# A change to a kernel

A Trainium2 kernel in raw Bass. Each change is traced through the code before it is run; then its result is given, and at the end why.

## The inputs

From the reference program:

~~~python
kernel_name = 'mk_xattn_ffn_d4_seqx_r8_e30cd0'
~~~

The reference program's inputs, by name, type and shape:

~~~text
x: float32 [4, 256, 128]
ctx_1024: float32 [4, 1601, 128]
mask_SxS2_fk1: float32 [256, 1601]
mask_1x1xSxS2_ik0: int32 [1, 1, 256, 1601]
L0_xattn_Wq: float32 [128, 128]
L0_xattn_bq: float32 [128]
L0_xattn_Wk: float32 [128, 128]
L0_xattn_bk: float32 [128]
L0_xattn_Wv: float32 [128, 128]
L0_xattn_bv: float32 [128]
L0_xattn_Wo: float32 [128, 128]
L0_xattn_bo: float32 [128]
L0_ffn_w_gate: float32 [512, 128]
L0_ffn_w_up: float32 [512, 128]
L0_ffn_w_down: float32 [128, 512]
L1_xattn_Wk: float32 [128, 128]
L1_xattn_Wv: float32 [128, 128]
L1_xattn_bv: float32 [128]
L1_xattn_Wq: float32 [128, 128]
L1_xattn_bq: float32 [128]
L1_xattn_Wo: float32 [128, 128]
L1_xattn_bo: float32 [128]
L1_ffn_ln1_w: float32 [128]
L1_ffn_ln1_b: float32 [128]
L1_ffn_w_qkv: float32 [128, 384]
L1_ffn_w_proj: float32 [128, 128]
L1_ffn_ln2_w: float32 [128]
L1_ffn_ln2_b: float32 [128]
L1_ffn_gate_w: float32 [128, 8]
L1_ffn_gate_b: float32 [8]
L1_ffn_w1: float32 [8, 128, 512]
L1_ffn_w2: float32 [8, 512, 128]
L2_xattn_w_q: float32 [128, 1024]
L2_xattn_w_k: float32 [128, 1024]
L2_xattn_w_v: float32 [128, 1024]
L2_xattn_w_o: float32 [1024, 128]
L2_ffn_clip_x: float32 [1]
L2_ffn_clip_down: float32 [1]
L2_ffn_w_gate: float32 [352, 128]
L2_ffn_w_up: float32 [352, 128]
L2_ffn_w_down: float32 [128, 352]
L3_xattn_Wq: float32 [128, 128]
L3_xattn_bq: float32 [128]
L3_xattn_Wk: float32 [128, 128]
L3_xattn_bk: float32 [128]
L3_xattn_Wv: float32 [128, 128]
L3_xattn_bv: float32 [128]
L3_xattn_Wo: float32 [128, 128]
L3_xattn_bo: float32 [128]
L3_ffn_U1: float32 [128, 32]
L3_ffn_V1: float32 [32, 512]
L3_ffn_b1: float32 [512]
L3_ffn_U2: float32 [512, 32]
L3_ffn_V2: float32 [32, 128]
L3_ffn_b2: float32 [128]
~~~

## The kernel

This version passes the check below. Parts that the changes do not touch are left out, as marked.

~~~python
from contextlib import ExitStack
import numpy as np
import concourse.bass as bass
from concourse import mybir
F32 = mybir.dt.float32
BF16 = mybir.dt.bfloat16
I32 = mybir.dt.int32
ALU = mybir.AluOpType
ACT = mybir.ActivationFunctionType
X = mybir.AxisListType.X
P = 128
D = 128
B, S, SC = 4, 256, 1601
TT = B * S // P
KT = (SC + P - 1) // P
SCP = KT * P
HEADS = 16
ROUND = 12582912.0
# ... lines 19 to 21 left out
FF0 = 512
FF2 = 352
FF2_CHUNKS = [(0, 128), (128, 128), (256, 96)]
EXPERTS, HID = 8, 512
VCOLS = 9
# ... lines 27 to 29 left out
def pipelined(eng, total, unroll, lag, step, peel=1):
    for v in range(min(peel, total // unroll)):
        for k in range(unroll):
            step(v, k)
    if total > unroll * peel:
        with eng.Fori(peel, total // unroll) as v:
            for k in range(unroll):
                step(v, k)
    for i in range(total, total + lag):
        step(i // unroll, i % unroll)
class Link:
    def __init__(self, eng, sem, per_step=0):
        self.eng, self.sem, self.per_step = eng, sem, per_step
        self.base, self.n = 0, 0
    def at(self, t):
        self.base, self.n = t * self.per_step, 0
    def __call__(self, ins):
        self.n += 1
        ins.then_inc(self.sem, 1)
        self.eng.wait_ge(self.sem, self.base + self.n)
class Core:
    def __init__(self, nc, ctx, inp):
        self.nc, self.ctx, self.inp = nc, ctx, inp
        self.sems = []
        self.x = self.sb(ctx, "x", [P, TT, D], F32)
        self.xn = self.sb(ctx, "xn", [P, TT, D], F32)
# ... lines 56 to 58 left out
        self.identb = self.sb(ctx, "identb", [P, P], BF16)
        self.ones = self.sb(ctx, "ones", [P, P], F32)
        self.eps = self.sb(ctx, "eps", [P, 1], F32)
        self.bank = [ctx.enter_context(nc.psum_tensor(f"bank{i}", [P, 512], F32)) for i in range(4)]
        self.wide = [ctx.enter_context(nc.psum_tensor(f"wide{i}", [P, 1024], F32)) for i in range(2)]
        self.bank += [w[:, 512 * i:512 * (i + 1)] for w in self.wide for i in range(2)]
    def sb(self, ctx, name, shape, dt):
        return ctx.enter_context(self.nc.sbuf_tensor(name, shape, dt))
    def sem(self, name):
        self.sems.append(self.nc.alloc_semaphore(name=name))
        return self.sems[-1]
    def end_layer(self):
        self.nc.clear_and_free_semaphores(self.sems)
        self.nc.all_engine_barrier()
        self.sems = []
# ... lines 74 to 89 left out
def layernorm_stage(core, name, src, dst, dstT=None, affine=None, loads=(), ahead=()):
    nc = core.nc
    loaded, affine_in = core.sem(name + "_loaded"), core.sem(name + "_affine_in")
    chain, dev_ready, dev_done = core.sem(name + "_chain"), core.sem(name + "_var"), core.sem(name + "_std")
    normed, turned, copied = core.sem(name + "_normed"), core.sem(name + "_turned"), core.sem(name + "_copied")
# ... lines 95 to 97 left out
    with ExitStack() as ctx:
# ... lines 99 to 145 left out
        def _(dve):
            link = Link(dve, chain)
# ... lines 148 to 176 left out
def split_project_stage(core, name, w, bias, scale, from_ctx, k_parts, q_stack, v_rows, clear, late_loads):
# ... lines 178 to 195 left out
    with ExitStack() as ctx:
# ... lines 197 to 205 left out
        def _(sp):
            if from_ctx:
                def load(v, k):
# ... lines 209 to 242 left out
        def _(pe):
# ... lines 244 to 246 left out
            def step(v, k):
                b = 2 * v + k
                first = isinstance(v, int) and b == 0
                src = ctxb[:, k, :] if from_ctx else core.xnT[:, :]
                if from_ctx:
                    pe.wait_ge(ctx_in[k], 16 * (v + 1))
                for c in range(n_ck):
                    if not (first and c < 2):
                        pe.wait_ge(k_evac, n_ck * b + c - 1)
                    pe.matmul(kbank[c % 2][:, 0:ck], w[:, 1, :], src[:, c * ck:(c + 1) * ck],
                              start=True, stop=True).then_inc(k_ready, 1)
                for g, (kt, m) in enumerate(groups):
                    if not (first and g < 2):
                        pe.wait_ge(v_evac, ng * b + g - 1)
                    for j in range(m):
                        ins = pe.matmul(vbank[g % 2][:, j * P:(j + 1) * P], src[:, (kt + j) * P:(kt + j + 1) * P],
                                        w[:, 2, :], start=True, stop=True)
                    ins.then_inc(v_ready, 1)
# ... lines 265 to 269 left out
        def _(act):
# ... lines 271 to 274 left out
            def step(v, k):
                b = 2 * v + k
                first = isinstance(v, int) and v == 0
                if not first:
                    act.wait_ge(part3, b - 1)
                for c in range(n_ck):
                    act.wait_ge(k_ready, n_ck * b + c + 1)
                    act.activation(kf[:, k, c * ck:(c + 1) * ck], kbank[c % 2][:, 0:ck], ACT.Identity,
                                   bias=bias[:, 1:2]).then_inc(k_evac, 1)
                act.wait_ge(k_evac, n_ck * (b + 1))
                if not first:
                    act.wait_ge(k_stored[k], 48 * v)
                act.activation(kp[:, k, 0, :], kf[:, k, :], ACT.Copy).then_inc(part1, 1)
                act.wait_ge(rest, b + 1)
                act.activation(kp[:, k, 1, :], kf[:, k, :], ACT.Copy).then_inc(part2, 1)
# ... lines 290 to 294 left out
        def _(dve):
# ... lines 296 to 305 left out
            dve.tensor_tensor(qp[:, 2, :], qf[:, :], qp[:, 1, :], ALU.subtract).then_inc(qpart3, 1)
            def step(v, k):
                b = 2 * v + k
                first = isinstance(v, int) and v == 0
                dve.wait_ge(part1, b + 1)
                dve.tensor_tensor(kf[:, k, :], kf[:, k, :], kp[:, k, 0, :], ALU.subtract).then_inc(rest, 1)
                for g, (kt, m) in enumerate(groups):
                    dve.wait_ge(v_ready, ng * b + g + 1)
                    if g == 0 and not first:
                        dve.wait_ge(v_stored[k], 16 * v)
                    out = vb[:, k, :, kt * VCOLS:(kt + m) * VCOLS].rearrange("p h (t d) -> p t h d", d=VCOLS)[:, :, :, 0:8]
                    src = vbank[g % 2][:, 0:m * P].rearrange("p (t h d) -> p t h d", t=m, h=HEADS)
                    for j in range(m):
                        ins = dve.tensor_copy(out[:, j], src[:, j])
                    ins.then_inc(v_evac, 1)
                dve.wait_ge(part2, b + 1)
                dve.wait_ge(rest, b + 1)
                dve.tensor_tensor(kp[:, k, 2, :], kf[:, k, :], kp[:, k, 1, :], ALU.subtract).then_inc(part3, 1)
            if nb == 1:
# ... lines 325 to 466 stand in the diff
    GROUPS = [(0, 1), (1, 3), (3, 7), (7, SLOTS)]
    sorted_in = nc.dram_tensor("moe_sorted_in", (SLOTS * P, D), F32, kind="Internal").ap()
    sorted_out = nc.dram_tensor("moe_sorted_out", (SLOTS * P, D), F32, kind="Internal").ap()
    gc = core.sem("moe_chain")
    names = ("logits_ready", "picked", "counted", "ranks_ready", "count_ready", "placed", "slots_ready", "scattered",
             "turned", "turned_in", "up_ready", "gelu_done", "down_ready", "drained", "stored", "summed", "blank", "filled")
    (logits_ready, picked, counted, ranks_ready, count_ready, placed, slots_ready, scattered, turned, turned_in, up_ready,
     gelu_done, down_ready, drained, stored, summed, blank, filled) = (core.sem("moe_" + s) for s in names)
# ... lines 475 to 478 left out
    with ExitStack() as ctx:
        sb = lambda n, shape, dt=F32: core.sb(ctx, "moe_" + n, shape, dt)
# ... lines 481 to 483 left out
        before, base, after = sb("before", [P, EXPERTS, EXPERTS]), sb("base", [P, EXPERTS]), sb("after", [P, EXPERTS])
        at, row, row_i = sb("at", [P, TT, EXPERTS]), sb("row", [P, TT]), sb("row_i", [P, TT], mybir.dt.uint32)
        passed, which = sb("passed", [P, SLOTS, EXPERTS]), sb("which", [P, SLOTS])
# ... lines 487 to 492 left out
        g_bank, up_bank, t_bank, d_bank = core.bank[0], core.bank[1:3], core.bank[3:5], core.bank[5:7]
# ... lines 494 to 583 left out
        def _(dve):
            link = Link(dve, gc)
# ... lines 586 to 636 left out
def ffn2_stage(core, w_gu, w_down, clips):
# ... lines 638 to 641 left out
     silu_done, gu_read, down_ready, scaled, out_turned, w_copied, xq_ready) = (core.sem("ffn2_" + s) for s in names)
    top_done = core.sem("ffn2_top_done")
    N = B * S
    NC = len(FF2_CHUNKS)
    with ExitStack() as ctx:
        sb = lambda n, shape, dt: core.sb(ctx, "ffn2_" + n, shape, dt)
        am = sb("am", [P, 2 * NC + 1], F32)
        inv = sb("inv", [P, 2 * NC + 1], F32)
        wr = sb("wr", [P, 2 * NC, D], F32)
# ... lines 651 to 655 left out
        xr = sb("xr", [P, N], F32)
        xq = sb("xq", [P, N], BF16)
# ... lines 658 to 660 left out
        sx = sb("sx", [P, 2], F32)
        rx = sb("rx", [P, 2], F32)
        fs = sb("fs", [P, 2 * NC + 1], F32)
        gs = sb("gs", [P, 2, 512], F32)
        h = sb("h", [P, NC, N], F32)
        hq = sb("hq", [P, NC, N], BF16)
# ... lines 667 to 669 left out
        tb = bank[0][:, :].bitcast(BF16)
# ... lines 671 to 777 left out
def ffn3_stage(core, u1, v1, b1, u2, v2, b2):
    nc = core.nc
    names = ("p_ready", "p_out", "h_ready", "gelu_done", "q_ready", "q_out", "o_ready", "biased", "added", "stored")
    p_ready, p_out, h_ready, gelu_done, q_ready, q_out, o_ready, biased, added, stored = (core.sem("ffn3_" + s) for s in names)
    NC = FF3 // P
    with ExitStack() as ctx:
        pT = core.sb(ctx, "ffn3_pT", [RANK, B * S], F32)
        hT = core.sb(ctx, "ffn3_hT", [P, 2, NC, 512], F32)
# ... lines 786 to 788 left out
        half = lambda c: slice(c * 512, (c + 1) * 512)
# ... lines 790 to 838 left out
def quad_attention_stage(core, name, acc, wot, load_operands, load_values, ks, qx, vs, mask, maskT):
    nc = core.nc
    UNITS, QUADS = B * HEADS, B * HEADS // 4
    RING, PRT, V_RING = 6, 6, 3
    TURN = 3
    half = (SC + 1) // 2
    PIECES = [(qt, at, min(half, SC - at)) for qt in range(2) for at in (0, half)]
    GROUPS = [(kt, min(2, KT - kt)) for kt in range(0, KT, 2)]
    NG = len(GROUPS)
    CHUNKS = [(0, 7), (7, KT)]
# ... lines 849 to 851 left out
     recip_done, normed, mixed, mixed_out, out_ready, added, setup) = (core.sem(f"{name}_{s}") for s in names)
    loaded = [core.sem(f"{name}_loaded{i}") for i in range(RING)]
    v_loaded = [core.sem(f"{name}_v_loaded{i}") for i in range(V_RING)]
    S_WIDE, BANKS, U_BANK = core.wide, core.bank[0:3], core.bank[3]
    LAST = UNITS + TURN + 4
    with ExitStack() as ctx:
# ... lines 858 to 899 left out
        def _(pe):
# ... lines 901 to 925 left out
            def turned_group(s, g):
# ... lines 927 to 934 left out
                for j in range(m):
                    at, keys = (kt + j) * P, min(P, SC - (kt + j) * P)
# ... lines 937 to 1013 left out
        def _(act):
# ... lines 1015 to 1028 left out
            for s in range(LAST):
                for g in range(NG):
# ... lines 1031 to 1037 left out
                    if g == 3 and pair_rows(s) is not None:
                        p = pair_rows(s)
                        at = 2 * p % RING
# ... lines 1041 to 1068 left out
        def _(dve):
            dve.memset(prT[:, :, KT - 1, :], 0.0).then_inc(setup, 1)
            dve.memset(U_BANK[:, 0:S], 0.0).then_inc(setup, 1)
            def maximum(s, n):
# ... lines 1073 to 1075 left out
                qt, at, w = PIECES[n]
# ... lines 1077 to 1086 left out
            def normalise(s):
# ... lines 1088 to 1091 left out
                dve.wait_ge(u_turned, q + 1)
                if q % 4 == 0 and q > 0:
                    dve.wait_ge(mixed, q // 4)
                dve.reciprocal(rtot[:, :, :], lanes[:, :, :, 8]).then_inc(recip_done, 1)
                dve.wait_ge(recip_done, q + 1)
                out = heads_out[:, :, q % 4 * 32:(q % 4 + 1) * 32].rearrange("p t (j d) -> p t j d", j=4)
                dve.tensor_tensor(out, lanes[:, :, :, 0:8], rtot[:, :, :].unsqueeze(3).broadcast_to([P, 2, 4, 8]),
                                  ALU.mult).then_inc(normed, 1)
            for s in range(LAST):
# ... lines 1101 to 1105 left out
                if batch_end(s) is not None:
                    b = batch_end(s)
                    tiles = acc[:, 2 * b:2 * b + 2, :]
                    dve.wait_ge(out_ready, b + 1)
# ... lines 1110 to 1116 stand in the diff
    half = (SC + 1) // 2
    PIECES = [(qt, at, min(half, SC - at)) for qt in range(2) for at in (0, half)]
    GROUPS = [[(qt, kt) for kt in range(g, g + 4)] for qt in range(2) for g in range(0, KT - 1, 4)] + [[(0, KT - 1), (1, KT - 1)]]
    NG = len(GROUPS)
# ... lines 1121 to 1131 stand in the diff
    def quad_chunk(s):
        q, i = (s - 5) // 4, (s - 5) % 4
        return (q, i) if s >= 5 and i < len(CHUNKS) and q < QUADS else None
    def quad_end(s):
        return quad_chunk(s) is not None and quad_chunk(s)[1] == len(CHUNKS) - 1
# ... lines 1137 to 1141 left out
    def present(s, item):
        return live(s, 1) if item[0] == "T" else batch_end(s) is not None
# ... lines 1144 to 1146 left out
    for u in range(UNITS):
# ... lines 1148 to 1157 left out
    with ExitStack() as ctx:
        sc = core.sb(ctx, name + "_sc", [P, 2, 2, KT * P], F32)
        prT = core.sb(ctx, name + "_prT", [P, PRT, KT, S], F32)
        mx = core.sb(ctx, name + "_mx", [P, 2, 2, 2], F32)
        nmx = core.sb(ctx, name + "_nmx", [P, 2, 2], F32)
        u_sb = core.sb(ctx, name + "_u", [P, S], F32)
# ... lines 1164 to 1169 stand in the diff
            for u in range(UNITS):
                b, h = u // HEADS, u % HEADS
                if u >= RING:
                    sp.wait_ge(scored, 4 * (u - RING) + 4)
                load_operands(sp, b, h, u % RING, loaded[u % RING])
                if u % 4 == 0:
                    q = u // 4
# ... lines 1177 to 1182 stand in the diff
                if at_slot[s, item] < 3:
                    return
                t, before = slots[at_slot[s, item] - 3]
                if before == "mix":
                    pe.wait_ge(mixed_out, batch_end(t) + 1)
                elif before == "out":
                    pe.wait_ge(added, batch_end(t) + 1)
                else:
                    wait_turned_out(pe, t - 1, int(before[1:]))
            def score_bank(s, n, i):
                if not live(s, 0):
                    return
                qt, at, w = PIECES[n]
                if i == 0:
                    if n == 0:
                        pe.wait_ge(loaded[s % RING], 64 * (s // RING + 1))
                    if 4 * s + n >= 2:
                        pe.wait_ge(drained, 4 * s + n - 1)
# ... lines 1201 to 1203 left out
                if i == 1:
                    ins.then_inc(scored, 1)
            def turn(s, g):
                if not live(s, 1):
                    return
                u = s - 1
                if g == 0:
                    pe.wait_ge(setup, 2)
# ... lines 1212 to 1217 left out
                                       core.ident[:, :])
                ins.then_inc(turned, 1)
            def values(s):
                if quad_chunk(s) is None:
# ... lines 1222 to 1227 stand in the diff
                        pe.wait_ge(normed, q)
                for g in groups:
                    wait_turned_out(pe, 4 * q + 3, g)
                for kt in range(first, last):
                    for j in range(4):
                        ins = pe.matmul(U_BANK[32 * j:32 * j + VCOLS, 0:S], vs[:, q % V_RING, j, kt * VCOLS:(kt + 1) * VCOLS],
# ... lines 1234 to 1236 left out
            def turn_u(s):
# ... lines 1238 to 1243 left out
                ins.then_inc(u_turned, 1)
# ... lines 1245 to 1296 left out
        def _(act):
            copy = lambda out, src: act.activation(out, src, ACT.Copy)
            def exponent(s, qt):
# ... lines 1300 to 1302 left out
                act.activation(sc[:, s % 2, qt, 0:SC], sc[:, s % 2, qt, 0:SC], ACT.Exp, bias=nmx[:, s % 2, qt:qt + 1],
                               scale=1.0).then_inc(exp_done, 1)
# ... lines 1305 to 1324 left out
        def _(dve):
            dve.memset(sc[:, :, :, SC:], 0.0).then_inc(setup, 1)
            dve.memset(U_BANK[:, 0:S], 0.0).then_inc(setup, 1)
            def maximum(s, n):
                if not live(s, 0):
                    return
                qt, at, w = PIECES[n]
# ... lines 1332 to 1334 left out
                dve.tensor_tensor_reduce(sc[:, s % 2, qt, at:at + w], S_WIDE[n % 2][:, 0:w], mask(qt, at, w), 1.0, LOWEST,
                                         ALU.add, ALU.max, mx[:, s % 2, qt, n % 2:n % 2 + 1]).then_inc(drained, 1)
                if n % 2 == 1:
                    dve.wait_ge(drained, 4 * s + n + 1)
                    if s >= 2:
                        dve.wait_ge(exp_done, 2 * (s - 2) + qt + 1)
                    dve.tensor_reduce(nmx[:, s % 2, qt:qt + 1], mx[:, s % 2, qt, :], X, ALU.max, negate=True).then_inc(max_ready, 1)
            def normalise(s):
# ... lines 1343 to 1346 left out
                dve.wait_ge(u_turned, q + 1)
                if q % 4 == 0 and q > 0:
                    dve.wait_ge(mixed, q // 4)
                dve.reciprocal(rtot[:, :, :], lanes[:, :, :, 8]).then_inc(recip_done, 1)
                dve.wait_ge(recip_done, q + 1)
                out = heads_out[:, :, q % 4 * 32:(q % 4 + 1) * 32].rearrange("p t (j d) -> p t j d", j=4)
                dve.tensor_tensor(out, lanes[:, :, :, 0:8], rtot[:, :, :].unsqueeze(3).broadcast_to([P, 2, 4, 8]),
                                  ALU.mult).then_inc(normed, 1)
# ... lines 1355 to 1360 stand in the diff
                maximum(s, 1)
                maximum(s, 2)
                copied(s, 4)
                if batch_end(s) is not None:
                    b = batch_end(s)
                    tiles = acc[:, 2 * b:2 * b + 2, :]
                    dve.wait_ge(out_ready, b + 1)
                    dve.tensor_tensor(tiles, tiles, bank_of(s, "out")[:, 0:S].rearrange("p (t d) -> p t d", t=2),
                                      ALU.add).then_inc(added, 1)
# ... lines 1370 to 1375 stand in the diff
    blocks = len(src)
    cols = src[0].shape[1]
    kts, n_ck = cols // P, cols // ck
# ... lines 1379 to 1388 left out
    with ExitStack() as ctx:
# ... lines 1390 to 1397 left out
        def part(n, j):
# ... lines 1399 to 1403 left out
        half = lambda t, c: t[:, c * 512:(c + 1) * 512]
# ... lines 1405 to 1479 left out
        def _(dve):
# ... lines 1481 to 1490 left out
            for i in range(blocks):
# ... lines 1492 to 1514 left out
                if i < len(mask_work):
                    for step in mask_work[i]:
                        step(dve).then_inc(masked, 1)
            done = sum(len(steps) for steps in mask_work)
            if done:
# ... lines 1520 to 1526 stand in the diff
    v_rows = nc.dram_tensor(name + "_v_rows", (B, P, HEADS, KT * VCOLS), F32, kind="Internal").ap()
    STACK, RING, V_RING, LAST_ROW = 72, 6 if replaced else 4, 3, MAX_ROW + 6
    half = (SC + 1) // 2
    with ExitStack() as ctx:
        sb = lambda n, shape, dt=F32: core.sb(ctx, f"{name}_{n}", shape, dt)
        w, wot, cols, bo = sb("w", [P, 3, D]), sb("wot", [P, D]), sb("cols", [P, 3]), sb("bo", [P, D])
        mask = sb("mask", [P, 2, SC])
        maskT = sb("maskT", [P, KT, S], BF16) if replaced else None
        k_words = sb("ks", [P, RING * half])
        q_words = sb("qx", [P, RING * S // 2])
        ks = k_words[:, :].bitcast(BF16).rearrange("p (s c) -> p s c", s=RING)
        qx = q_words[:, :].bitcast(BF16).rearrange("p (s c) -> p s c", s=RING)
        vs = sb("vs", [P, V_RING, 4, KT * VCOLS])
        mask_in = core.sem(name + "_mask_in")
        loads = [(w[:, :, :], inp[name + "_w"]), (wot[:, :], inp[name + "_wot"]), (cols[:, :], inp[name + "_cols"]),
                 (bo[:, :], inp[name + "_bo"].partition_broadcast(P))]
        with ExitStack() as inner:
# ... lines 1544 to 1563 left out
            def masking(out, given, at, size, first):
                def step(dve):
                    if first:
                        dve.wait_ge(mask_in, 16 * sum(sem is mask_in for _, _, sem in ahead))
                    return change(dve, out[:, at:at + size], given[:, at:at + size])
                return step
            mask_work = [[] for _ in range(B)]
            for out, given in whole:
                n = out.shape[1]
                size = (n + 2) // 3
                for i in range(1, B):
                    at = (i - 1) * size
                    mask_work[i].append(masking(out, given, at, min(size, n - at), out is whole[0][0] and i == 1))
            layernorm_stage(core, ln, core.x, core.xn, core.xnT, loads=loads, ahead=ahead)
            project_stage(core, name + "_proj", w, cols, 8.0 ** -0.5, [core.ctxT[:, b, :] for b in range(B)], src_in, SCP // 4,
                          lambda b: [(k_parts[b, :, i, :, :], i) for i in range(3)], lambda j, i: q_stack[:, j, i, :, :],
                          lambda b: v_rows[b, :, :, :], (cols[:, 2:3], wot[:, :], bo[:, :], acc), mask_work)
        def load(sp, b, h, k, sem):
            for j in range(3):
                sp.dma_start(ks[24 * j:24 * (j + 1), k, 0:SC],
                             k_parts[b, h, :, :, 0:SC].rearrange("i d c -> (i d) c")).then_inc(sem, 16)
            sp.dma_start(qx[0:STACK, k, :], q_stack[h, :, :, :, b * S:(b + 1) * S].rearrange("j i d c -> (j i d) c")).then_inc(sem, 16)
        def load_values(sp, b, h, k, sem):
            sp.dma_start(vs[:, k, :, :], v_rows[b, :, h:h + 4, :]).then_inc(sem, 16)
        tile = lambda qt, at, n: mask[:, qt, at:at + n]
        if replaced:
# ... lines 1590 to 1596 stand in the diff
    PER_BATCH, KTS = HEADS // 2, S // P
    STACK, ROWS_AT, TURN, PV, OUT = 72, 2, 3, 6, 7
    MIX, LAST = QUADS - B, PAIRS + B * 2 + 2
# ... lines 1600 to 1602 left out
    names = ("scored", "max_ready", "cut", "cut_done", "rows_ready", "rows_in", "turned", "exp_done", "pv_done",
             "u_out", "u_turned", "recip_done", "normed", "mixed", "mixed_out", "out_ready", "added", "setup")
    with ExitStack() as ctx:
        k_words = core.sb(ctx, name + "_ks", [P, HEADS * B * S // 2], F32)
        q_words = core.sb(ctx, name + "_qx", [P, HEADS * B * S // 2], F32)
        ks = k_words[:, :].bitcast(BF16).rearrange("p (h c) -> p h c", h=HEADS)
        qx = q_words[:, :].bitcast(BF16).rearrange("p (h c) -> p h c", h=HEADS)
        vs = core.sb(ctx, name + "_vs", [P, HEADS, B * KTS * VCOLS], F32)
        half = B * S // 2
        pads = [(words[STACK:MAX_ROW + 6, :].rearrange("p (h e c) -> p h e c", e=2, c=half)[:, :, e, :],
# ... lines 1613 to 1620 left out
        S_WIDE, W_BANK, U_BANK, R_BANK = core.wide, core.bank[0:2], core.bank[2], core.bank[3]
# ... lines 1622 to 1652 left out
        def _(pe):
            def scores(p):
# ... lines 1655 to 1659 left out
                for e in range(2):
                    for qt in range(2):
                        at = (2 * e + qt) * S
# ... lines 1663 to 1677 left out
            def turned_scores(p):
                b, h = place(p)
                pe.wait_ge(rows_in, p + 1)
                for e in range(2):
                    if p > 0:
                        pe.wait_ge(exp_done, 2 * (p - 1) + e + 1)
                    for kt in range(KTS):
                        at = b * S + kt * P
# ... lines 1686 to 1809 left out
def one_head_layer(core, name, acc, w, cols, bo, ctxn, ctxn_in):
    nc = core.nc
    TILES, TURN, PV, OUT, ADD = 2 * B, 3, 4, 5, 6
# ... lines 1813 to 1815 left out
    wqt, wk, wv, wot = (w[:, i, :] for i in range(4))
# ... lines 1817 to 1820 left out
     max_ready, exp_done, turned, pv_done, u_out, wo_done, recip_done, added) = (core.sem(f"{name}_{s}") for s in names)
    turned_out = [core.sem(f"{name}_turned_out{i}") for i in range(2)]
    s_bank, t_bank, u_bank, o_bank = core.bank[0:4], core.bank[4:6], core.bank[6], core.bank[7]
# ... lines 1824 to 1983 left out
def pair_layer(core, name, acc, wq, wk, wv, wo):
# ... lines 1985 to 1987 left out
    RING = core.bank[0:3]
    U_BANK, S_WIDE = core.bank[3], core.wide
# ... lines 1990 to 2009 left out
    PIECES = [(0, 1024), (1024, SC - 1024)]
    def score_count(s, p, h):
        return 4 * s + 2 * p + h + 1
    with ExitStack() as ctx:
# ... lines 2014 to 2031 left out
        def _(pe):
# ... lines 2033 to 2046 left out
            def scores(s, p):
# ... lines 2048 to 2051 left out
                at, width = PIECES[p]
# ... lines 2053 to 2154 left out
        def _(act):
            copy = lambda out, src: act.activation(out, src, ACT.Copy)
            for s in range(-2, STEPS + 2):
                for k in (0, 1, 2, 3, 4, 7, 8, 10):
                    take(act, copy, None, s, k, freed_by_act)
                if 0 <= s < STEPS:
                    act.wait_ge(max_ready, s + 1)
                    for h in range(2):
                        if h == 0 and s >= 4:
                            act.wait_ge(recip_done, s - 3)
                        act.activation(sc[:, s % 2, h, 0:SC], sc[:, s % 2, h, 0:SC], ACT.Exp, bias=nmx[:, s % 2, h:h + 1],
                                       scale=1.0, accum_out=tot[:, s % 4, h:h + 1]).then_inc(exp_done, 1)
        @block.vector
        def _(dve):
# ... lines 2169 to 2172 left out
            def drain(s, p):
                at, w = PIECES[p]
# ... lines 2175 to 2180 left out
            for s in range(-2, STEPS + 2):
# ... lines 2182 to 2188 left out
                if 2 <= s <= STEPS + 1:
# ... lines 2190 to 2196 left out
                    dve.scalar_tensor_tensor(tile, U_BANK[:, P:2 * P], rtot[:, t % 2, 0:1], tile, ALU.mult,
                                             ALU.add).then_inc(added, 1)
                    dve.wait_ge(added, 2 * t + 1)
                    dve.scalar_tensor_tensor(tile, RING[6 % 3][:, 0:P], rtot[:, t % 2, 1:2], tile, ALU.mult,
                                             ALU.add).then_inc(added, 1)
                if 0 <= s < STEPS:
                    drain(s, 1)
                    dve.wait_ge(drained, score_count(s, 1, 1))
                    dve.tensor_reduce(nmx[:, s % 2, :], mx[:, s % 2, :, :], X, ALU.max, negate=True).then_inc(max_ready, 1)
                take(dve, dve.tensor_copy, scaled, s, 9, freed_by_dve)
                take(dve, dve.tensor_copy, scaled, s, 11, freed_by_dve)
            dve.wait_ge(added, 2 * STEPS)
# ... lines 2209 to 2212 left out
        def _(dve):
            dve.memset(tile, 0.0).then_inc(done, 1)
            dve.wait_ge(done, 1)
def build(nc, inp):
# ... lines 2217 to 2228 stand in the diff
            w, cols, bo, ctxn = sb("a1_w", [P, 4, D]), sb("a1_cols", [P, 2]), sb("a1_bo", [P, D]), sb("a1_ctxn", [P, B, KT, D])
            ctxn_in = [core.sem(f"a1_ctxn_in{b}") for b in range(B)]
            layernorm_stage(core, "ln1a", core.x, core.xn, core.xnT, loads=[
                (w[:, :, :], inp["a1_w"]), (cols[:, :], inp["a1_cols"]), (bo[:, :], inp["a1_bo"].partition_broadcast(P))],
                ahead=[(ctxn[:, b, :, :], inp["ctxn"][:, b, :, :], ctxn_in[b]) for b in range(B)])
            one_head_layer(core, "a1", core.x, w, cols[:, :], bo[:, :], ctxn, ctxn_in)
        core.end_layer()
        with ExitStack() as ctx:
            sb = lambda n, shape, dt=F32: core.sb(ctx, n, shape, dt)
            y = sb("f1_y", [P, TT, D])
            layernorm_stage(core, "ln1f", core.x, y)
            with ExitStack() as inner:
                sbi = lambda n, shape, dt=F32: core.sb(inner, n, shape, dt)
                w, wot, zeros = sbi("m1_w", [P, 3, D]), sbi("m1_wot", [P, D]), sbi("m1_zeros", [P, 512])
                layernorm_stage(core, "ln1s", y, core.xn, core.xnT, affine=(inp["ln1_w"], inp["ln1_b"]), loads=[
# ... lines 2244 to 2248 left out
            w2s, w_in = sb("e1_w2", [P, EXPERTS * HID]), core.sem("e1_w_in")
# ... lines 2250 to 2257 left out
        with ExitStack() as ctx:
            sb = lambda n, shape, dt=F32: core.sb(ctx, n, shape, dt)
            wq, wk, wv = (sb("a2_" + n, [P, HEADS * 64]) for n in ("wq", "wk", "wv"))
# ... lines 2261 to 2333 left out
def kernel(**inputs):
# ... lines 2335 to 2338 left out
    inp = {n: nc.dram_tensor("in_" + n, a.shape, mybir.dt.from_np(a.dtype), kind="ExternalInput").ap()
           for n, a in arrays.items()}
    inp["out"] = nc.dram_tensor("out_x", (B * S, D), F32, kind="ExternalOutput").ap()
# ... lines 2342 to 2344 left out
~~~

## The check

Each version is built for the chip and then run in the instruction-level simulator with its race detector on. The run must end, and the outputs must be finite and agree with the reference within bounds. A version can fail by a data race, a semaphore race, a deadlock, NaN or inf, wrong values, a read of memory that it has not written, or a refusal by the build. The simulator fills memory that was never written with NaN and refuses most reads of bytes that still belong to an earlier tile.

## Change 1, to the kernel above

~~~diff
--- before.py
+++ after.py
@@ -325,142 +325,124 @@
                 step(0, 0)
             else:
                 pipelined(dve, nb, 2, 0, step)
-def ffn0_stage(core, w):
+def ffn0_stage(core, wq, mean):
     nc = core.nc
-    wc, xc, hc, fc, gc = (core.sem("ffn0_" + s) for s in ("w_chain", "x_chain", "h_chain", "f_chain", "g_chain"))
-    names = ("sums_ready", "x_quantized", "x_turned", "x_ready", "gu_ready", "silu_done", "h_quantized", "h_turned",
-             "h_ready", "down_ready", "added")
-    (sums_ready, x_quantized, x_turned, x_ready, gu_ready, silu_done, h_quantized, h_turned, h_ready, down_ready,
-     added) = (core.sem("ffn0_" + s) for s in names)
+    names = ("scale_chain", "rounded", "x_quantized", "x_turned", "x_ready", "scales", "gu_ready", "silu_done", "gu_read",
+             "h_chain", "h_rounded", "h_quantized", "h_turned", "h_ready", "down_ready", "added")
+    (scale_chain, rounded, x_quantized, x_turned, x_ready, scales, gu_ready, silu_done, gu_read, h_chain, h_rounded,
+     h_quantized, h_turned, h_ready, down_ready, added) = (core.sem("ffn0_" + s) for s in names)
+    TURN, DOWN = 2, 3
     with ExitStack() as ctx:
-        part = core.sb(ctx, "ffn0_part", [P, 3], F32)
-        mean = core.sb(ctx, "ffn0_mean", [P, 3], F32)
-        inv = core.sb(ctx, "ffn0_inv", [P, 3], F32)
-        wr = core.sb(ctx, "ffn0_wr", [P, 3, FF0], F32)
-        wq = core.sb(ctx, "ffn0_wq", [P, 3, FF0], BF16)
-        am = core.sb(ctx, "ffn0_am", [P, TT], F32)
-        sx = core.sb(ctx, "ffn0_sx", [P, TT], F32)
-        fgu = core.sb(ctx, "ffn0_fgu", [P, 2, TT], F32)
-        xr = core.sb(ctx, "ffn0_xr", [P, TT, D], F32)
-        xq = core.sb(ctx, "ffn0_xq", [P, TT, D], BF16)
-        xqT = core.sb(ctx, "ffn0_xqT", [P, B * S], BF16)
-        gs = core.sb(ctx, "ffn0_gs", [P, 2, FF0], F32)
-        hs = core.sb(ctx, "ffn0_hs", [P, 2, FF0], F32)
-        ham = core.sb(ctx, "ffn0_ham", [P, 2], F32)
-        hsc = core.sb(ctx, "ffn0_hsc", [P, 2], F32)
-        hf = core.sb(ctx, "ffn0_hf", [P, 2], F32)
-        hq = core.sb(ctx, "ffn0_hq", [P, 2, FF0], BF16)
-        hT = core.sb(ctx, "ffn0_hT", [P, 2, FF0], BF16)
+        sb = lambda n, shape, dt=F32: core.sb(ctx, "ffn0_" + n, shape, dt)
+        back = sb("back", [P, 1])
+        am, sx = sb("am", [P, TT]), sb("sx", [P, TT])
+        fgu, f_down = sb("fgu", [P, 2, TT]), sb("f_down", [P, 1])
+        xr, xq, xqT = sb("xr", [P, TT, D]), sb("xq", [P, TT, D], BF16), sb("xqT", [P, B * S], BF16)
+        gs, hs = sb("gs", [P, 2, FF0]), sb("hs", [P, 2, FF0])
+        ham, hsc, hf = sb("ham", [P, TT]), sb("hsc", [P, TT]), sb("hf", [P, TT])
+        hq, hT = sb("hq", [P, 2, FF0], BF16), sb("hT", [P, 2, FF0], BF16)
         block = ctx.enter_context(nc.Block())
         g_bank, u_bank, t_bank, d_bank = core.bank[0:2], core.bank[2:4], core.bank[4:6], core.bank[6:8]
         tb = [t_bank[i][:, :].bitcast(BF16) for i in range(2)]
-        def live(v, k, lag):
-            return not isinstance(v, int) or 0 <= 2 * v + k - lag < TT
-        def early(v, k, lag, n):
-            return isinstance(v, int) and 2 * v + k - lag < n
         @block.tensor
         def _(pe):
-            pe.wait_ge(wc, 1)
-            pe.matmul(g_bank[0][:, 0:3], core.ones[:, :], part[:, :], start=True, stop=True).then_inc(sums_ready, 1)
-            pe.wait_ge(x_quantized, 1)
-            for t in range(TT):
-                ins = pe.transpose(tb[t // 4][:, t % 4 * P:(t % 4 + 1) * P], xq[:, t, :], core.identb[:, :])
-            ins.then_inc(x_turned, 1)
-            pe.wait_ge(x_ready, 2)
-            def step(v, k):
-                t = 2 * v + k
-                if live(v, k, 0):
-                    if not early(v, k, 0, 2):
-                        pe.wait_ge(h_quantized, t - 1)
-                    pe.matmul(g_bank[k][:, :], xqT[:, bass.ts(t, P)], wq[:, 0, :], start=True, stop=True)
-                    pe.matmul(u_bank[k][:, :], xqT[:, bass.ts(t, P)], wq[:, 1, :], start=True, stop=True).then_inc(gu_ready, 1)
-                if live(v, k, 1):
-                    j = 1 - k
-                    pe.wait_ge(h_quantized, t)
-                    if not early(v, k, 1, 2):
-                        pe.wait_ge(h_ready, t - 2)
+            for half in range(2):
+                pe.wait_ge(x_quantized, half + 1)
+                for t in range(4 * half, 4 * half + 4):
+                    ins = pe.transpose(tb[half][:, t % 4 * P:(t % 4 + 1) * P], xq[:, t, :], core.identb[:, :])
+                ins.then_inc(x_turned, 1)
+            for s in range(TT + DOWN):
+                if s < TT:
+                    pe.wait_ge(x_ready, s // 4 + 1)
+                    if s >= 2:
+                        pe.wait_ge(gu_read, s - 1)
+                    pe.matmul(g_bank[s % 2][:, :], xqT[:, s * P:(s + 1) * P], wq[:, 0, :], start=True, stop=True)
+                    pe.matmul(u_bank[s % 2][:, :], xqT[:, s * P:(s + 1) * P], wq[:, 1, :], start=True, stop=True).then_inc(gu_ready, 1)
+                if 0 <= s - TURN < TT:
+                    t = s - TURN
+                    pe.wait_ge(h_quantized, t + 1)
+                    if t < 2:
+                        pe.wait_ge(x_ready, 2)
+                    else:
+                        pe.wait_ge(h_ready, t - 1)
                     for c in range(4):
-                        ins = pe.transpose(tb[j][:, c * P:(c + 1) * P], hq[:, j, c * P:(c + 1) * P], core.identb[:, :])
+                        ins = pe.transpose(tb[t % 2][:, c * P:(c + 1) * P], hq[:, t % 2, c * P:(c + 1) * P], core.identb[:, :])
                     ins.then_inc(h_turned, 1)
-                    pe.wait_ge(h_ready, t)
-                    if not early(v, k, 1, 2):
-                        pe.wait_ge(added, t - 2)
+                if s >= DOWN:
+                    t = s - DOWN
+                    pe.wait_ge(h_ready, t + 1)
+                    if t >= 2:
+                        pe.wait_ge(added, t - 1)
                     for c in range(4):
-                        ins = pe.matmul(d_bank[j][:, 0:D], hT[:, j, c * P:(c + 1) * P], wq[:, 2, c * P:(c + 1) * P],
+                        ins = pe.matmul(d_bank[t % 2][:, 0:D], hT[:, t % 2, c * P:(c + 1) * P], wq[:, 2, c * P:(c + 1) * P],
                                         start=(c == 0), stop=(c == 3))
                     ins.then_inc(down_ready, 1)
-            pipelined(pe, TT, 2, 1, step, peel=2)
         @block.scalar
         def _(act):
+            for half in range(2):
+                act.wait_ge(rounded, half + 1)
+                act.activation(xq[:, 4 * half:4 * half + 4, :], xr[:, 4 * half:4 * half + 4, :], ACT.Identity,
+                               bias=back[:, :]).then_inc(x_quantized, 1)
             act.wait_ge(x_turned, 1)
             act.activation(xqT[:, 0:512], tb[0][:, 0:512], ACT.Copy).then_inc(x_ready, 1)
-            act.wait_ge(fc, 3)
-            def step(v, k):
-                t = 2 * v + k
-                if live(v, k, 0):
-                    act.wait_ge(gu_ready, t + 1)
-                    if not early(v, k, 0, 2):
-                        act.wait_ge(h_quantized, t - 1)
-                    act.activation(gs[:, k, :], g_bank[k][:, :], ACT.Silu, scale=fgu[:, 0, bass.ts(t, 1)]).then_inc(silu_done, 1)
-                if live(v, k, 1):
-                    j = 1 - k
-                    act.wait_ge(h_turned, t)
-                    if not early(v, k, 1, 2):
-                        act.wait_ge(down_ready, t - 2)
-                    act.activation(hT[:, j, :], tb[j][:, 0:FF0], ACT.Copy).then_inc(h_ready, 1)
-            pipelined(act, TT, 2, 1, step, peel=2)
+            for s in range(TT + DOWN):
+                if s < TT:
+                    act.wait_ge(scales, 1)
+                    act.wait_ge(gu_ready, s + 1)
+                    if s >= 2:
+                        act.wait_ge(gu_read, s - 1)
+                    act.activation(gs[:, s % 2, :], g_bank[s % 2][:, :], ACT.Silu, scale=fgu[:, 0, s:s + 1]).then_inc(silu_done, 1)
+                if s >= DOWN:
+                    t = s - DOWN
+                    act.wait_ge(h_turned, t + 1)
+                    if t >= 2:
+                        act.wait_ge(down_ready, t - 1)
+                    act.activation(hT[:, t % 2, :], tb[t % 2][:, 0:FF0], ACT.Copy).then_inc(h_ready, 1)
+                if 0 <= s - 1 < TT:
+                    t = s - 1
+                    act.wait_ge(h_rounded, t + 1)
+                    if t >= 2:
+                        act.wait_ge(h_turned, t - 1)
+                    act.activation(hq[:, t % 2, :], hs[:, t % 2, :], ACT.Identity, bias=back[:, :]).then_inc(h_quantized, 1)
         @block.vector
         def _(dve):
-            wl, xl, fl = Link(dve, wc), Link(dve, xc), Link(dve, fc)
-            wl(dve.tensor_reduce(part[:, :], w[:, :, :], X, ALU.add, apply_absolute_value=True))
-            xl(dve.tensor_reduce(am[:, :], core.xn[:, :, :], X, ALU.max, apply_absolute_value=True))
-            xl(dve.tensor_scalar(am[:, :], am[:, :], 1e-5, None, ALU.max))
-            xl(dve.reciprocal(sx[:, :], am[:, :]))
-            xl(dve.tensor_scalar(sx[:, :], sx[:, :], 127.0, None, ALU.mult))
+            link = Link(dve, scale_chain)
+            dve.memset(back[:, :], -ROUND)
+            link(dve.tensor_reduce(am[:, :], core.xn[:, :, :], X, ALU.max, apply_absolute_value=True))
+            link(dve.tensor_scalar(am[:, :], am[:, :], 1e-5, 1.0 / 127.0, ALU.max, ALU.mult))
+            link(dve.reciprocal(sx[:, :], am[:, :]))
             for t in range(TT):
                 ins = dve.tensor_scalar(xr[:, t, :], core.xn[:, t, :], sx[:, t:t + 1], ROUND, ALU.mult, ALU.add)
-            xl(ins)
-            xl(dve.tensor_scalar(xr[:, :, :], xr[:, :, :], ROUND, 127.0, ALU.subtract, ALU.min))
-            dve.tensor_scalar(xq[:, :, :], xr[:, :, :], -128.0, None, ALU.max).then_inc(x_quantized, 1)
-            dve.wait_ge(sums_ready, 1)
-            wl(dve.tensor_scalar(mean[:, :], g_bank[0][:, 0:3], 1.0 / (FF0 * D), 1e-5, ALU.mult, ALU.max))
-            wl(dve.reciprocal(inv[:, :], mean[:, :]))
-            for i in range(3):
-                ins = dve.tensor_scalar(wr[:, i, :], w[:, i, :], inv[:, i:i + 1], ROUND, ALU.mult, ALU.add)
-            wl(ins)
-            wl(dve.tensor_scalar(wr[:, :, :], wr[:, :, :], ROUND, 1.0, ALU.subtract, ALU.min))
-            wl(dve.tensor_scalar(wq[:, :, :], wr[:, :, :], -1.0, None, ALU.max))
-            fl(dve.tensor_scalar(am[:, :], am[:, :], 1.0 / 127.0, None, ALU.mult))
+                if t % 4 == 3:
+                    ins.then_inc(rounded, 1)
+            dve.tensor_scalar(f_down[:, :], mean[:, 2:3], 1.0 / 127.0, None, ALU.mult)
             dve.tensor_scalar(fgu[:, 0, :], am[:, :], mean[:, 0:1], None, ALU.mult)
-            fl(dve.tensor_scalar(fgu[:, 1, :], am[:, :], mean[:, 1:2], None, ALU.mult))
-            fl(dve.tensor_scalar(mean[:, 2:3], mean[:, 2:3], 1.0 / 127.0, None, ALU.mult))
-            dve.wait_ge(x_turned, 1)
+            dve.tensor_scalar(fgu[:, 1, :], am[:, :], mean[:, 1:2], None, ALU.mult).then_inc(scales, 1)
+            dve.wait_ge(scales, 1)
+            dve.wait_ge(x_turned, 2)
             dve.tensor_copy(xqT[:, 512:1024], tb[1][:, 0:512]).then_inc(x_ready, 1)
-            hl = Link(dve, hc, 6)
-            def step(v, k):
-                t = 2 * v + k
-                if live(v, k, 0):
-                    hl.at(t)
-                    dve.wait_ge(silu_done, t + 1)
-                    hl(dve.scalar_tensor_tensor(hs[:, k, :], u_bank[k][:, :], fgu[:, 1, bass.ts(t, 1)], gs[:, k, :],
-                                                ALU.mult, ALU.mult))
-                    hl(dve.tensor_reduce(ham[:, k:k + 1], hs[:, k, :], X, ALU.max, apply_absolute_value=True))
-                    hl(dve.tensor_scalar(ham[:, k:k + 1], ham[:, k:k + 1], 1e-5, None, ALU.max))
-                    hl(dve.reciprocal(hsc[:, k:k + 1], ham[:, k:k + 1]))
-                    if not early(v, k, 0, 2):
-                        dve.wait_ge(added, t - 1)
-                    dve.tensor_scalar(hf[:, k:k + 1], ham[:, k:k + 1], mean[:, 2:3], None, ALU.mult)
-                    hl(dve.tensor_scalar(hsc[:, k:k + 1], hsc[:, k:k + 1], 127.0, None, ALU.mult))
-                    hl(dve.tensor_scalar(hs[:, k, :], hs[:, k, :], hsc[:, k:k + 1], ROUND, ALU.mult, ALU.add))
-                    if not early(v, k, 0, 2):
-                        dve.wait_ge(h_turned, t - 1)
-                    dve.tensor_scalar(hq[:, k, :], hs[:, k, :], ROUND, 127.0, ALU.subtract, ALU.min).then_inc(h_quantized, 1)
-                if live(v, k, 1):
-                    j = 1 - k
-                    dve.wait_ge(down_ready, t)
-                    tile = core.x[:, t - 1, :]
-                    dve.scalar_tensor_tensor(tile, d_bank[j][:, 0:D], hf[:, j:j + 1], tile, ALU.mult, ALU.add).then_inc(added, 1)
-            pipelined(dve, TT, 2, 1, step, peel=2)
+            chain = Link(dve, h_chain)
+            for s in range(TT + DOWN):
+                if s < TT:
+                    h = hs[:, s % 2, :]
+                    dve.wait_ge(silu_done, s + 1)
+                    if s >= 2:
+                        dve.wait_ge(h_quantized, s - 1)
+                    dve.scalar_tensor_tensor(h, u_bank[s % 2][:, :], fgu[:, 1, s:s + 1], gs[:, s % 2, :],
+                                             ALU.mult, ALU.mult).then_inc(gu_read, 1)
+                    dve.wait_ge(gu_read, s + 1)
+                    chain(dve.tensor_reduce(ham[:, s:s + 1], h, X, ALU.max, apply_absolute_value=True))
+                    chain(dve.tensor_scalar(ham[:, s:s + 1], ham[:, s:s + 1], 1e-5, None, ALU.max))
+                    chain(dve.reciprocal(hsc[:, s:s + 1], ham[:, s:s + 1]))
+                    dve.tensor_scalar(hf[:, s:s + 1], ham[:, s:s + 1], f_down[:, :], None, ALU.mult)
+                    chain(dve.tensor_scalar(hsc[:, s:s + 1], hsc[:, s:s + 1], 127.0, None, ALU.mult))
+                    dve.tensor_scalar(h, h, hsc[:, s:s + 1], ROUND, ALU.mult, ALU.add).then_inc(h_rounded, 1)
+                if s >= DOWN:
+                    t = s - DOWN
+                    dve.wait_ge(down_ready, t + 1)
+                    dve.scalar_tensor_tensor(core.x[:, t, :], d_bank[t % 2][:, 0:D], hf[:, t:t + 1], core.x[:, t, :],
+                                             ALU.mult, ALU.add).then_inc(added, 1)
+            dve.wait_ge(added, TT)
 def routed_moe_stage(core, y, z, w1, w2s, w_in, gw, gb, rank, upper, steps):
     nc = core.nc
     SLOTS, RING = TT + EXPERTS - 1, 4
@@ -1110,7 +1092,7 @@
                     dve.tensor_tensor(tiles, tiles, bank_of(s, "out")[:, 0:S].rearrange("p (t d) -> p t d", t=2),
                                       ALU.add).then_inc(added, 1)
             dve.wait_ge(added, B)
-def row_quad_stage(core, name, acc, wot, load_operands, load_values, ks, qs, vs, mask):
+def row_quad_stage(core, name, acc, wot, load_operands, load_values, ks, qs, vs, mask, weights):
     nc = core.nc
     UNITS, QUADS = B * HEADS, B * HEADS // 4
     RING, PRT, V_RING = 4, 6, 3
@@ -1121,11 +1103,13 @@
     CHUNKS = [(0, 4, (0, 3)), (4, 8, (1, 4)), (8, KT, (2, 5, 6))]
     LAST = UNITS + 9
     names = ("scored", "drained", "max_ready", "exp_done", "turned", "freed_by_act", "freed_by_dve", "pv_done", "u_out",
-             "u_turned", "recip_done", "normed", "mixed", "mixed_out", "out_ready", "added", "setup")
+             "u_turned", "recip_done", "normed", "mixed", "mixed_out", "out_ready", "added", "setup", "w_in", "w_chain",
+             "w_summed")
     (scored, drained, max_ready, exp_done, turned, freed_by_act, freed_by_dve, pv_done, u_out, u_turned, recip_done,
-     normed, mixed, mixed_out, out_ready, added, setup) = (core.sem(f"{name}_{s}") for s in names)
+     normed, mixed, mixed_out, out_ready, added, setup, w_in, w_chain, w_summed) = (core.sem(f"{name}_{s}") for s in names)
     loaded = [core.sem(f"{name}_loaded{i}") for i in range(RING)]
     v_loaded = [core.sem(f"{name}_v_loaded{i}") for i in range(V_RING)]
+    raw, raw_dram, wq, mean = weights
     S_WIDE, BANKS, U_BANK = core.wide, core.bank[0:3], core.bank[3]
     def live(s, lag):
         return 0 <= s - lag < UNITS
@@ -1164,6 +1148,8 @@
         rtot = core.sb(ctx, name + "_rtot", [P, 2, 4], F32)
         heads_out = core.sb(ctx, name + "_heads", [P, 2, D], F32)
         outT = core.sb(ctx, name + "_outT", [P, S], F32)
+        part = core.sb(ctx, name + "_part", [P, 3], F32)
+        inv = core.sb(ctx, name + "_inv", [P, 3], F32)
         block = ctx.enter_context(nc.Block())
         @block.sync
         def _(sp):
@@ -1177,6 +1163,8 @@
                     if q >= V_RING:
                         sp.wait_ge(pv_done, q - V_RING + 1)
                     load_values(sp, b, h, q % V_RING, v_loaded[q % V_RING])
+            sp.wait_ge(scored, 4 * (UNITS - 2))
+            sp.dma_start(raw, raw_dram).then_inc(w_in, 16)
         @block.tensor
         def _(pe):
             def bank_free(s, item):
@@ -1222,6 +1210,10 @@
                     return
                 q, i = quad_chunk(s)
                 first, last, groups = CHUNKS[i]
+                if (q, i) == (QUADS - 1, len(CHUNKS) - 1):
+                    pe.wait_ge(w_chain, 1)
+                    pe.wait_ge(drained, 4 * UNITS)
+                    pe.matmul(S_WIDE[0][:, 0:3], core.ones[:, :], part[:, :], start=True, stop=True).then_inc(w_summed, 1)
                 if i == 0:
                     pe.wait_ge(v_loaded[q % V_RING], 16 * (q // V_RING + 1))
                     if q > 0:
@@ -1355,6 +1347,18 @@
             def copied(s, g):
                 if live(s, 1) and not by_act(s - 1, g):
                     evacuate(dve, dve.tensor_copy, s, g, freed_by_dve)
+            def quantise_weights():
+                link = Link(dve, w_chain)
+                dve.wait_ge(w_in, 16)
+                link(dve.tensor_reduce(part[:, :], raw, X, ALU.add, apply_absolute_value=True))
+                dve.wait_ge(w_summed, 1)
+                link(dve.tensor_scalar(mean, S_WIDE[0][:, 0:3], 1.0 / (FF0 * D), 1e-5, ALU.mult, ALU.max))
+                link(dve.reciprocal(inv[:, :], mean))
+                for i in range(3):
+                    ins = dve.tensor_scalar(raw[:, i, :], raw[:, i, :], inv[:, i:i + 1], ROUND, ALU.mult, ALU.add)
+                link(ins)
+                link(dve.tensor_scalar(raw, raw, ROUND, 1.0, ALU.subtract, ALU.min))
+                link(dve.tensor_scalar(wq, raw, -1.0, None, ALU.max))
             for s in range(LAST):
                 maximum(s, 0)
                 copied(s, 0)
@@ -1370,6 +1374,8 @@
                 normalise(s)
                 maximum(s, 3)
                 copied(s, 6)
+                if s == UNITS:
+                    quantise_weights()
             dve.wait_ge(added, B)
 def project_stage(core, name, w, bias, scale, src, src_in, ck, k_rows, q_rows, v_rows, row=None, mask_work=()):
     nc = core.nc
@@ -1520,7 +1526,7 @@
                 dve.wait_ge(masked, done)
             if row:
                 dve.wait_ge(row_in, 2)
-def masked_head_layer(core, name, ln, acc, replaced):
+def masked_head_layer(core, name, ln, acc, replaced, weights=None):
     nc, inp = core.nc, core.inp
     k_parts = nc.dram_tensor(name + "_k_parts", (B, HEADS, 3, 8, SCP), BF16, kind="Internal").ap()
     q_stack = nc.dram_tensor(name + "_q_stack", (HEADS, 3, 3, 8, B * S), BF16, kind="Internal").ap()
@@ -1590,7 +1596,8 @@
             quad_attention_stage(core, name + "_attn", acc, wot[:, :], load, load_values, ks, qx, vs, tile,
                                  lambda kt: maskT[:, kt, :])
         else:
-            row_quad_stage(core, name + "_attn", acc, wot[:, :], load, load_values, ks, qx, vs, tile)
+            raw = k_words[:, 0:3 * FF0].rearrange("p (i c) -> p i c", i=3)
+            row_quad_stage(core, name + "_attn", acc, wot[:, :], load, load_values, ks, qx, vs, tile, (raw, *weights))
 def self_attention_layer(core, name, acc, qkv_w, zeros, wot):
     nc = core.nc
     UNITS, PAIRS, QUADS = B * HEADS, B * HEADS // 2, B * HEADS // 4
@@ -2217,12 +2224,12 @@
     with ExitStack() as top:
         core = Core(nc, top, inp)
         start_stage(core)
-        masked_head_layer(core, "a0", "ln0a", core.x, False)
-        core.end_layer()
         with ExitStack() as ctx:
-            w = core.sb(ctx, "f0_w", [P, 3, FF0], F32)
-            layernorm_stage(core, "ln0f", core.x, core.xn, loads=[(w[:, :, :], inp["f0_w"])])
-            ffn0_stage(core, w)
+            wq, mean = core.sb(ctx, "f0_wq", [P, 3, FF0], BF16), core.sb(ctx, "f0_mean", [P, 3], F32)
+            masked_head_layer(core, "a0", "ln0a", core.x, False, (inp["f0_w"], wq[:, :, :], mean[:, :]))
+            core.end_layer()
+            layernorm_stage(core, "ln0f", core.x, core.xn)
+            ffn0_stage(core, wq, mean)
         core.end_layer()
         with ExitStack() as ctx:
             sb = lambda n, shape, dt=F32: core.sb(ctx, n, shape, dt)
~~~

### Trace

1. Hunks in order.
   - `ffn0_stage` takes `wq, mean` instead of `w`. Three engine programs are rewritten, with new semaphores and a `back` bias tile. xq and hq move to the scalar engine, and the loops are unrolled with lags 1, 2 and 3.
   - `row_quad_stage` gains `weights`, `w_in`, `w_chain`, `w_summed`, tiles `part` and `inv`, a tail DMA into `raw`, a matmul into `S_WIDE[0][:, 0:3]`, and `quantise_weights` at `s == UNITS`.
   - `masked_head_layer` passes `raw = k_words[:, 0:3 * FF0]`.
   - `build` allocates `f0_wq` and `f0_mean` around the a0 layer.

2. Does the `raw` DMA overwrite live K slots? `raw` is words 0 to 1535. Each slot of `ks` is half = 801 words, so slots 0 and 1 cover words 0 to 1601 and slot 2 starts at 1602. SP waits `scored >= 4*(64-2) = 248`, so units 0..61 are scored. Units 62 and 63 sit in slots 62%4=2 and 63%4=3. 1536 < 1602, so no live operand is hit. The last loads of slots 0 and 1 (units 60 and 61) were consumed by those scores.

3. `S_WIDE[0]`: the matmul waits `drained, 4*UNITS` = 256, so every score piece has left both wide tensors. The vector engine reads the result only after `w_summed >= 1`. `part` is written under `w_chain` 1, which the PE awaits. This closes the bank.

4. Can `quantise_weights` deadlock? It blocks the vector engine at s=64 until the PE reaches chunk (15, 2), where s-5 = 62, so s=67. Before that the PE needs `drained` 256 (`maximum(63, 3)`, in vector step 63) and the turned-out groups of unit 63. Those are copied at s=64, the vector engine's share before the call. It also needs `normed >= 15` at s=65. Quad 14 ends at s=63, and `normalise(s)` runs earlier in step 64; the guard that picks its step is in lines left out. No printed line puts it at 65. The batch 3 output work comes after quad 15. No cycle is shown.

5. Weight data: `(raw, *weights)` unpacks to `raw, raw_dram, wq, mean`. `raw` is read only after `w_in >= 16`. Successive vector steps are linked, so `mean`, `inv`, `raw` and `wq` are each waited for, and `wq` ends with its own wait. The formula matches the removed one. `f0_wq` is 3 KiB and `f0_mean` 12 bytes per partition; the full space total cannot be formed.

6. `back` in ffn0: the memset carries no increment. Its readers on the scalar engine wait `rounded`, which a later vector instruction raises. The Trainium skill calls the VectorE queue strict FIFO, and three linked waits lie between. `am`, `sx` and `fgu` are covered by links and by `scales`.

7. The main loop, s=0, 4 and 10.
   - s=0: the PE writes `g_bank[0]` and `u_bank[0]`. Silu waits `scales` 1 and `gu_ready` 1. The vector engine makes hs and raises `gu_read` to 1 and `h_rounded` to 1. The scalar engine makes hq for t=0 at its s=1.
   - s=4: the PE waits `gu_read` 3 (vector step 2). It transposes t=2 on `h_quantized` 3 (scalar step 3) and `h_ready` 1 (copy t=0, scalar step 3), then runs down t=1 on `h_ready` 2 (scalar step 4). That copy needs `h_turned` 2, from PE step 3.
   - s=10: down t=7 needs `h_ready` 8, whose copy needs `h_turned` 8 from PE step 9.
   - No loop of waits appears.

8. Ring reuse: `gs` waits `gu_read` s-1, hs waits `h_quantized` s-1, hq waits `h_turned` t-1, hT waits `down_ready` t-1, and `d_bank` waits `added` t-1. Each names the last reader two trips back. `ham`, `hsc` and `hf` have a column per tile.

9. The shared counter `x_ready` has two producers. The scalar engine does `act.wait_ge(x_turned, 1)`, then the copy to `xqT[:, 0:512]`, `.then_inc(x_ready, 1)`. The vector engine does `dve.wait_ge(x_turned, 2)`, then the copy to `xqT[:, 512:1024]`, `.then_inc(x_ready, 1)`. The old PE waited for 2, so either order served. The new one does `pe.wait_ge(x_ready, s // 4 + 1)`, which is 1 for s=0..3 and is meant to be the scalar engine's copy.

10. Question: is the scalar copy forced to finish before the vector one increments? `x_turned` 2 comes from PE half 1, after `x_quantized` 2. The scalar engine raises that with its second quantise, which precedes its copy in its own program. So at `x_turned` 2 the scalar copy may only just be issued. The vector engine waits on `x_turned` and its own `scales`, nothing that follows the scalar copy. The skill describes engines as independent and ordered only through semaphores.

11. Follow the bad order: the vector copy lands first and `x_ready` becomes 1. The PE then passes its s=0 wait and reads `xqT[:, 0:128]`, which the scalar engine has not finished writing. Either increment can meet the wait for 1. The `x_ready` 2 wait for t<2 comes only at s=2, too late for the matmuls at s=0 and 1.

12. Weighing: the attention-side changes close on `scored` 248 and `drained` 256, subject to the unprinted guard of `normalise`. The ffn0 loop closes. The one open fault is the wait for `x_ready` 1, which two unordered increments on different engines can satisfy. The ambiguity is in the program's ordering whatever the timing, so a race detector should name the semaphore first; the access race on `xqT` is its consequence. The forecast is a semaphore race.

Verdict before the run: it fails with a semaphore race (chance of passing: 10 in 100).

### Result

The version failed with a semaphore race.

~~~text
SemaphoreRace: DVE (I-8167) increments semaphore 114:ffn0_x_ready from 1 to 2 and is not ordered after PE (I-7940)'s wait for it >= 1, which can be met by Activation (I-8070) (incremented it to 1) and also by this update: on hardware the wait may pass after either.
~~~

## Trying a fix

Steps 9 to 11 found this fault. The PE wait (I-7940) is `x_ready` >= 1; Activation (I-8070) raises semaphore 114 to 1 and DVE (I-8167) to 2. Nothing orders DVE after either; waiting for `x_ready` 1 before its copy supplies that.

~~~diff
--- before.py
+++ after.py
@@ -421,4 +421,5 @@
             dve.wait_ge(scales, 1)
             dve.wait_ge(x_turned, 2)
+            dve.wait_ge(x_ready, 1)
             dve.tensor_copy(xqT[:, 512:1024], tb[1][:, 0:512]).then_inc(x_ready, 1)
             chain = Link(dve, h_chain)
~~~

The vector increment now follows the scalar one that the PE wait counts, so a count of 1 always means `xqT[:, 0:512]` is written. The scalar copy needs only `x_turned` 1 and its own quantises, so no cycle arises, and no tile or semaphore is added. The ring waits of steps 7 and 8 recount well; what remains is a fault later in `ffn0_stage` or beyond, hidden by this stop. Chance of passing: 88 in 100.

The patched version passed the check.

The run confirms that the added wait removes the reported race and that no later fault shows in the simulator; the patched version was not run on a chip. The patch cures the fault. It gives up the overlap of the vector copy with the scalar copy, although the two write disjoint halves of `xqT`. The printed lines show no other place that needs mending.

## Why change 1 failed

The rule comes from the message: an increment by another engine that could also meet a wait must be ordered after that wait or, as is settled for such waits, after the increments that the wait counted. Before the change, `pe.wait_ge(x_ready, 2)` needed both copies, so their order was free.

A chip could be harmed (not run). The Trainium skill's architecture page says engines run independently and meet only through semaphores, so the PE could multiply an `xqT` half that is still being written.

The trace in hindsight. Step 10 decided it: `x_turned` 2 does not imply that the scalar copy is done. Steps 9 and 11 named the wait and its two increments. Recounted and found to hold: 3 × 512 = 1536 words against slot 2 at 1602, `scored` 248, chunk (15, 2) at s = 67, `h_ready` 8 at s = 10.

Step 4 rested on the left-out guard of `normalise`. The patched version leaves those lines alone and passed, so no deadlock arises there in the simulator. That pass also settles, for the check, the space total left open in step 5. The trace named no second independent fault; the `xqT` access race is this fault's consequence.

To carry over. When a wait for the sum of two engines' increments is lowered to wait for only one of them, check that the other engine's increment is ordered after that wait, or after the increment that it counts; otherwise it can meet the wait in the first one's place.
